# A change to a kernel

A Trainium2 kernel in raw Bass. Each change is traced through the code before it is run; then its result is given, and at the end why.

## The inputs

From the reference program:

~~~python
kernel_name = 'mk_gnn_preln_d1_gnn_r8_1a0c58'
_drawn_inputs = setup_inputs
def setup_inputs(seed: int=0):
    np.random.seed(seed)
    _w = jnp.asarray
    def _rec_inputs():
        import jax
        import jax.numpy as jnp
        _gk = jax.random.key(seed)
        x = -0.0003713 + 1 * jax.random.normal(jax.random.fold_in(_gk, 1), (12500, 128), jnp.float32)
        _s = jax.random.randint(jax.random.fold_in(_gk, 2), (100000,), 0, 12500, jnp.int32)
        _d = jax.random.randint(jax.random.fold_in(_gk, 3), (100000,), 0, 12500, jnp.int32)
        _loop = jnp.arange(12500, dtype=jnp.int32)
        src = jnp.concatenate([_s, _d, _loop])
        dst = jnp.concatenate([_d, _s, _loop])
        _o = jnp.argsort(dst, stable=True)
        src = src[_o]
        dst = dst[_o]
        return (x, src, dst)
    x, src, dst = _rec_inputs()
    def _L0_gnn_setup():
        import jax, jax.numpy as jnp
        import numpy as np
        N_NODES = 12500
        N_EDGES = 75000
        H = 128
        NUM_STEPS = 5
        key = jax.random.key(seed)
        ks = jax.random.split(key, 8)
        s = 0.05
        return {'x': jax.random.normal(ks[0], (N_NODES, H), dtype=jnp.float32), 'edge_index': jax.random.randint(ks[1], (2, N_EDGES), 0, N_NODES, dtype=jnp.int64), 'W_msg': jax.random.normal(ks[2], (H, H), dtype=jnp.float32) * s, 'b_msg': jax.random.normal(ks[3], (H,), dtype=jnp.float32) * s, 'W_ih': jax.random.normal(ks[4], (3 * H, H), dtype=jnp.float32) * s, 'W_hh': jax.random.normal(ks[5], (3 * H, H), dtype=jnp.float32) * s, 'b_ih': jax.random.normal(ks[6], (3 * H,), dtype=jnp.float32) * s, 'b_hh': jax.random.normal(ks[7], (3 * H,), dtype=jnp.float32) * s}
    _L0_gnn_all = _L0_gnn_setup()
    _L0_gnn_in = {k: v for k, v in _L0_gnn_all.items() if k in ('W_msg', 'b_msg', 'W_ih', 'W_hh', 'b_ih', 'b_hh')}
    del _L0_gnn_all
    return {'x': x, 'src': src, 'dst': dst, 'L0_gnn_W_msg': _L0_gnn_in['W_msg'], 'L0_gnn_b_msg': _L0_gnn_in['b_msg'], 'L0_gnn_W_ih': _L0_gnn_in['W_ih'], 'L0_gnn_W_hh': _L0_gnn_in['W_hh'], 'L0_gnn_b_ih': _L0_gnn_in['b_ih'], 'L0_gnn_b_hh': _L0_gnn_in['b_hh']}
def setup_inputs(seed=0):
    import zlib
    import numpy as np
    out = dict(_drawn_inputs(seed))
    spreads = {}
    factors = {}
    for name, (base, spread) in spreads.items():
        noise = np.random.default_rng([zlib.crc32(name.encode()), seed]).standard_normal(out[name].shape)
        drawn = base * np.exp(spread * noise) if base else spread * noise
        out[name] = jnp.asarray(drawn.astype(out[name].dtype))
    for name, factor in factors.items():
        out[name] = (out[name] * factor).astype(out[name].dtype)
    return out
~~~

## The kernel

This version passes the check below. Parts that the changes do not touch are left out, as marked.

~~~python
from contextlib import ExitStack
import concourse.bass as bass
from concourse import mybir
ALU = mybir.AluOpType
ACT = mybir.ActivationFunctionType
AX_X = mybir.AxisListType.X
F32 = mybir.dt.float32
F16 = mybir.dt.float16
BF16 = mybir.dt.bfloat16
I32 = mybir.dt.int32
U16 = mybir.dt.uint16
P = 128
STEPS = 5
CHUNK = 512
# ... lines 15 to 22 left out
def build_fast(nc, ctx, flag_out, x, src, dst, W_msg, b_msg, W_ih, W_hh, b_ih, b_hh, out):
    N, H = x.shape
# ... lines 25 to 27 left out
    NPAD = NCH * CHUNK
    NT = -(-N // P)
    HALF = CHUNK // 2
    assert 0 < N - (NCH - 1) * CHUNK < HALF
    ND = NCH // 2
    NG = NCH - ND
    NH = 2 * NG - 1
    K = -(-E // (P * 2 * SC_HALF)) * 2 * SC_HALF
    FULL = E // K
    REM = E - FULL * K
    assert FULL == P - 1 and REM > 0
    OWN = CHUNK // P
    DT = NT + OWN
    SETS = 6
    TS = 6
    HT = SETS * TS
    G0 = ND * DT
# ... lines 45 to 50 stand in the diff
    DSETS = 2 * SETS
    TAIL = NT - DSETS * UNITS
    assert 0 < TAIL <= 2 and NT <= P
    RING = 3
    UW = UNITS * CHUNK
    HB = 8
# ... lines 57 to 71 left out
    def sem(name):
        return ctx.enter_context(nc.semaphore("fast_" + name))
    def step_sem(name):
        steps_only[name] = ctx.enter_context(nc.semaphore(name))
        return steps_only[name]
    with ExitStack() as mem:
        def sb(name, shape, dt):
            return mem.enter_context(nc.sbuf_tensor("f_" + name, shape, dt))
# ... lines 80 to 83 left out
        ps_r = psum("ps_r", [P, CHUNK], F32)
        ps_z = psum("ps_z", [P, CHUNK], F32)
        ps_in = psum("ps_in", [P, CHUNK], F32)
        ps_hn = psum("ps_hn", [P, CHUNK], F32)
        ps_rows = psum("ps_rows", [P, 8 * P], F16)
        ps_deg = psum("ps_deg", [P, CHUNK], F32)
        room = sb("room", [P, NT * 2 * H // 2], I32)
        src_sb = room[:, 0:K]
# ... lines 92 to 97 stand in the diff
        loc_f = src_sb.bitcast(F32)
        win_f = dst_sb.bitcast(F32)
        ohs = room[:, 0:2 * 12 * CHUNK // 2].bitcast(F16)
        ohd = room[:, 12 * CHUNK:12 * CHUNK + 2 * 12 * P // 2].bitcast(F16)
        stage = room[:, 8192:8192 + UW].bitcast(F16)
        hr = room[:].bitcast(F16)
        room2 = sb("room2", [P, (RING * UW + TAIL * CHUNK) // 2], I32)
        key_b = room2[:, 0:K // 2].bitcast(BF16)
        mask = room2[:, K // 2:K].bitcast(U16)
        hots = room2[:, K:K + 4 * HB * P // 2].bitcast(BF16)
        hot_l = [hots[:, a * HB * P:(a + 1) * HB * P] for a in range(2)]
        hot_w = [hots[:, a * HB * P:(a + 1) * HB * P] for a in range(2, 4)]
# ... lines 110 to 116 stand in the diff
        loc_g = sb("loc_g", [P, NH * HT], F32)
        xg = sb("xg", [P, 2, LNT, P], F32)
        xflat = xg[:].rearrange("p a t k -> p (a t k)")
# ... lines 120 to 140 left out
        iota_f = sb("iota_f", [P, P], F32)
# ... lines 142 to 144 left out
        ident_h = sb("ident_h", [P, P], F16)
        early_o = OH[:].bitcast(F32)
        before = early_o[:, 0:P]
# ... lines 148 to 155 stand in the diff
        at_winT = early_g[:, 2 * REL * NT:2 * REL * NT + REL * P].rearrange("p (k q) -> p k q", k=REL)
        tb = sb("tb", [P, 4, ND], F32)
        small = sb("small", [P, 8], F32)
        bad = sb("bad", [P, 8], F32)
        flag_sb = sb("flag_sb", [1, 1], I32)
        w_at = 2 * REL * NT + REL * P
# ... lines 162 to 185 left out
        zeros_ready = sem("zeros_ready")
        zeros_stored = sem("zeros_stored")
        weights_loaded = sem("weights_loaded")
        iota_done = sem("iota_done")
        dve_step = sem("dve_step")
        keys_counted = sem("keys_counted")
# ... lines 192 to 201 left out
        key_masked = sem("key_masked")
        key_ranked = sem("key_ranked")
        key_placed = sem("key_placed")
        key_carried = sem("key_carried")
        pos_ready = sem("pos_ready")
# ... lines 207 to 212 stand in the diff
        hot_used = sem("hot_used")
        deg_parts = sem("deg_parts")
# ... lines 215 to 227 left out
        w_turned = sem("w_turned")
        w_copied = sem("w_copied")
# ... lines 230 to 236 stand in the diff
        tail_loaded = step_sem("tail_loaded")
        dense_done = step_sem("dense_done")
        tails_done = step_sem("tails_done")
        rows_loaded = step_sem("rows_loaded")
        deg9_loaded = [sem("deg9_loaded_0"), sem("deg9_loaded_1")]
        idx_loaded = [step_sem(f"idx_loaded_{i}") for i in range(SETS)]
        gathered = [[step_sem(f"gathered_{a}_{j}") for j in range(TS)] for a in range(RING)]
        oh_ready = step_sem("oh_ready")
        sets_done = step_sem("sets_done")
        agg_done = step_sem("agg_done")
        s_ready = step_sem("s_ready")
        gates_done = step_sem("gates_done")
        rz_ready = step_sem("rz_ready")
        t_done = step_sem("t_done")
        t2_ready = step_sem("t2_ready")
        n_ready = step_sem("n_ready")
        upd_step = step_sem("upd_step")
        h_ready = step_sem("h_ready")
        rows_turned = step_sem("rows_turned")
        rows_copied = step_sem("rows_copied")
        fin_rows = [step_sem("fin_rows_0"), step_sem("fin_rows_1")]
        fin_ready = step_sem("fin_ready")
        out_stored = step_sem("out_stored")
# ... lines 260 to 269 left out
        def build_sets(eng, one):
            one(0, 0, UNITS, 0)
            with eng.Fori(0, (DSETS - 2) // 2) as bb:
                one(bb * 2 + 1, bb * (2 * UNITS) + UNITS + OWN, UNITS, 1)
                one(bb * 2 + 2, bb * (2 * UNITS) + 2 * UNITS + OWN, UNITS, 0)
            one(DSETS - 1, (DSETS - 1) * UNITS + OWN, UNITS, 1)
            one(DSETS, DSETS * UNITS + OWN, TAIL, 2)
        def gathered_chunk(mi):
            return (mi + ND) % (ND + 1) + ND
        def unit_tiles(b, v):
# ... lines 280 to 292 stand in the diff
            at = g * LNT * P
            sp.dma_start(hrows[at:at + LNT * P, :].rearrange("(t p) k -> p t k", p=P),
# ... lines 295 to 300 left out
        def _(sp):
# ... lines 302 to 314 left out
            sp.wait_ge(zeros_ready, 1)
            zeros = hT[:].bitcast(F16)
            sp.dma_start(hrows[NPAD:2 * NPAD, :].rearrange("(p r) k -> p (r k)", p=P), zeros).then_inc(zeros_stored, 16)
            sp.dma_start(hrows[NT * P:NPAD, :].rearrange("(p r) k -> p (r k)", p=P),
                         zeros[:, 0:(NPAD - NT * P) // P * 2 * H]).then_inc(zeros_stored, 16)
# ... lines 320 to 345 left out
            fast = sp.value_load(flag_sb[0:1, 0:1], min_val=0, max_val=1)
            with sp.If(fast > 0):
# ... lines 348 to 354 stand in the diff
                            sp.sem_inc(stage_free[1], 1)
# ... lines 356 to 364 stand in the diff
                        if b is not 0:
                            if par:
                                sp.wait_ge(a_stored[0], mi * (8 * DSETS) + (b + 1) * 8)
                            else:
                                sp.wait_ge(a_stored[1], mi * (8 * DSETS) + b * 8)
                            sp.sem_inc(stage_free[1 - par], 1)
                    build_sets(sp, one)
                def load_idx(i, h_next, par):
                    at = (par * (NH * HT) + h_next * HT + i * TS).with_bounds(max_val=2 * NH * HT - TS)
                    sp.dma_start(idx_slot[:, i * TS:(i + 1) * TS], idx_tab[:, bass.ds(at, TS)]).then_inc(idx_loaded[i], 16)
                def next_idx(h, i):
                    for j in range(TS):
                        sp.wait_ge(gathered[i % RING][j], h * 32 + (16 * (i // RING + 1) - 32))
                    sp.sem_inc(sp_turns, 1)
                    load_idx(i, (h + (NH - 1)) % NH, (h // NH) % 2)
                def load_a(number, slot):
                    at = ((number % (ND * DSETS)) * P).with_bounds(max_val=(ND * DSETS - 1) * P)
                    sp.dma_start(a_ring[:, slot * UW:(slot + 1) * UW], adj[bass.ds(at, P), :]).then_inc(a_loaded[slot], 16)
                for i in range(SETS):
                    sp.dma_start(idx_slot[:, i * TS:(i + 1) * TS], idx_tab[:, (NH - 1) * HT + i * TS:(NH - 1) * HT + (i + 1) * TS]).then_inc(idx_loaded[i], 16)
                for i in range(2):
                    sp.dma_start(a_ring[:, i * UW:(i + 1) * UW], adj[i * P:(i + 1) * P, :]).then_inc(a_loaded[i], 16)
                with sp.Fori(0, STEPS) as s:
                    sp.wait_ge(rows_stored, s * (16 * NCH) + 16 * NLN)
                    sp.sem_inc(sp_turns, 1)
# ... lines 390 to 396 left out
                    with sp.Fori(0, ND) as mi:
                        q = s * NCH + mi * 2 + 2
                        sp.wait_ge(tails_done, s * ND + mi + 1)
                        sp.sem_inc(sp_turns, 1)
                        sp.dma_start(a_tail, adj_tail[bass.ds(mi * P, P), :]).then_inc(tail_loaded, 16)
                        for half in range(2):
                            for i in range(SETS):
                                a = s * (ND * DSETS) + mi * DSETS + half * SETS + i
                                sp.wait_ge(dense_done, a + 1)
                                sp.sem_inc(sp_turns, 1)
                                load_a(a + 2, (i + 2) % RING)
                                next_idx(s * NH + mi * 2 + (half + 2), i)
                            if half == 0:
                                sp.wait_ge(gates_done, q - 1)
                                sp.sem_inc(sp_turns, 1)
# ... lines 412 to 414 left out
                for i in range(2):
                    sp.wait_ge(a_loaded[i], 16 * (STEPS * ND * DSETS // RING + 1))
                for i in range(SETS):
                    sp.wait_ge(idx_loaded[i], 16 * (STEPS * NH + 1))
                par = STEPS % 2
# ... lines 420 to 432 left out
        def _(pool):
            nc.gpsimd.iota(iota_i[:], pattern=[[1, CHUNK]], base=0, channel_multiplier=0).then_inc(iota_done, 1)
            nc.gpsimd.iota(part_i[:], pattern=[[0, 1]], base=0, channel_multiplier=1).then_inc(iota_done, 1)
            pool.wait_ge(rec_filled, 16)
            with pool.Fori(1, TURNS + 1) as i:
                for h in range(2):
                    pool.wait_ge(slots_filled[h], i)
                    pool.sem_inc(pool_turns, 1)
# ... lines 441 to 447 left out
            with pool.If(fast > 0):
                with pool.Fori(0, STEPS) as s:
                    pool.wait_ge(rows_stored, s * (16 * NCH) + 16 * NLN)
                    with pool.Fori(s * NH + 1, s * NH + (NH + 1)) as h:
                        for i in range(SETS):
                            pool.wait_ge(sets_done, h * SETS + (i + 2 - SETS))
                            pool.wait_ge(idx_loaded[i], h * 16)
                            pool.sem_inc(pool_turns, 1)
                            for j in range(TS):
                                k, m = (i % RING) * TS + j, i * TS + j
                                nc.gpsimd.indirect_dma_start(
                                    G[:, k * 2 * H:(k + 1) * 2 * H], None, hrows,
                                    bass.IndirectOffsetOnAxis(ap=idx_slot[:, m:m + 1], axis=0)
                                    ).then_inc(gathered[i % RING][j], 16)
        @block.scalar
        def _(act):
            def fill_half(i, h, wait):
# ... lines 465 to 469 left out
                nc.scalar.copy(sc_rec[:, lo_c:hi_c], rec[:, bass.ds(col, SC_HALF)]).then_inc(slots_filled[h], 1)
            for seg in range(len(CUTS) - 1):
                first, last = CUTS[seg] // (2 * SC_HALF), CUTS[seg + 1] // (2 * SC_HALF)
                act.wait_ge(pos_ready, seg + 1)
# ... lines 474 to 476 left out
                with act.Fori(max(first, 1), last) as i:
# ... lines 478 to 481 left out
                nc.scalar.activation(std[:], mv[:, :, 1], ACT.Sqrt).then_inc(std_ready, 1)
            act.wait_ge(flag_ready, 1)
# ... lines 484 to 490 stand in the diff
                            act.wait_ge(stage_free[2], mi + 1)
# ... lines 492 to 502 stand in the diff
                    nc.scalar.mul(to, bank[:], 1.0 / SCALE).then_inc(s_ready, 1)
                def gates(q):
                    act.wait_ge(gates_done, q)
                    act.wait_ge(h_ready, q)
                    nc.scalar.activation(r_sb, ps_r[:], ACT.Sigmoid, bias=bsum[:, 0:1])
                    nc.scalar.activation(z_sb, ps_z[:], ACT.Sigmoid, bias=bsum[:, 1:2]).then_inc(rz_ready, 1)
# ... lines 509 to 511 left out
                def rows(q, s, c):
                    act.wait_ge(rows_turned, q + 1)
                    act.wait_ge(rows_stored, q * 16 + (16 * NLN - 16))
                    nc.scalar.copy(rowbuf, ps_rows[:]).then_inc(rows_copied, 1)
                    act.wait_ge(rows_copied, q + 1)
                    at = ((s + 1) % 2) * NPAD + c * CHUNK
                    act.dma_start(hrows[bass.ds(at, CHUNK), :].rearrange("(b p) k -> p b k", p=P),
                                  rowbuf.rearrange("p (b k) -> p b k", k=2 * H)).then_inc(rows_stored, 16)
# ... lines 520 to 530 left out
                with act.Fori(0, STEPS) as s:
                    scale_sum(s * NCH + 1, ps_g, S_g)
                    pair(s, 0, True)
                    with act.Fori(1, ND) as mi:
                        pair(s, mi, False)
                    gates(s * NCH + NCH)
                    rows(s * NCH + (NCH - 1), s, ND - 1)
                    new(s * NCH + NCH)
                    rows(s * NCH + NCH, s, NCH - 2)
# ... lines 540 to 547 stand in the diff
                pe.matmul(ps_hn[0:NT, 0:ND], lhsT=past_win[:, k, :], rhs=cnt[:, k:ND * REL:REL], start=(k == 0), stop=(k == REL - 1))
            pe.matmul(ps_deg[:, 0:1], lhsT=after1, rhs=small[:, 0:1], start=True, stop=True).then_inc(prefix_ready, 1)
            for k in range(REL):
                mm = pe.transpose(ps_d[0:NT, k * P:(k + 1) * P], at_win[:, k, :], ident[:])
            mm.then_inc(windows_turned, 1)
            pe.wait_ge(slots_based, 1)
            for k in range(REL):
                mm = pe.matmul(ps_g[:, k * ND:(k + 1) * ND], lhsT=at_winT[0:NT, k, :], rhs=tb[0:NT, 3, :], start=True, stop=True)
            mm.then_inc(base_picked, 1)
            pe.wait_ge(bad_ready, 1)
            pe.matmul(ps_deg[:, 0:8], lhsT=ones_f, rhs=bad[:], start=True, stop=True).then_inc(bad_summed, 1)
# ... lines 559 to 566 left out
            pe.matmul(ps_hn[0:1, 0:3 * P], lhsT=bmsg_sb[:, 0:1], rhs=wihT[:], start=True, stop=True).then_inc(w_turned, 1)
            pe.sem_inc(hot_used, 2)
# ... lines 569 to 576 left out
            pe.matmul(ps_r[0:NW, 0:P], lhsT=zeros_h[0:1, 0:NW], rhs=zeros_h[:, 0:P], start=False, stop=True).then_inc(hot_used, 1)
# ... lines 578 to 584 left out
            pe.wait_ge(lnT_copied, NT)
# ... lines 586 to 589 left out
            with pe.If(fast > 0):
                pe.sem_inc(sets_done, 4)
                pe.sem_inc(dense_done, 1)
                pe.sem_inc(tails_done, 1)
                pe.sem_inc(rows_turned, 1)
                with pe.Fori(0, ND) as mi:
                    def one(b, tile0, units, par):
# ... lines 597 to 606 stand in the diff
                                mm = pe.matmul(unit_bank(v, par)[:], lhsT=ohd[:, k * P:(k + 1) * P], rhs=ohs[:, k * CHUNK:(k + 1) * CHUNK],
                                               start=(n == 0), stop=(n == len(tiles) - 1))
                            mm.then_inc(unit_built, 1)
# ... lines 610 to 623 left out
                def gather_tile(h, i, j, half):
                    k = (i % RING) * TS + j
                    yield_to = ps_g[:, half * HALF:(half + 1) * HALF]
                    pe.wait_ge(gathered[i % RING][j], h)
# ... lines 628 to 630 left out
                def gates(q, S, d9, loads, c):
# ... lines 632 to 642 left out
                    pe.matmul(ps_hn[:], lhsT=whhT[:, w], rhs=h_c, start=True, stop=True)
                    pe.matmul(ps_in[:], lhsT=wfT[:, w], rhs=S, start=True, stop=False)
                    pe.matmul(ps_in[:], lhsT=c9[:, w], rhs=d_c, start=False, stop=True).then_inc(gates_done, 1)
                def turn(q):
                    pe.wait_ge(h_ready, q + 1)
                    pe.wait_ge(rows_copied, q)
                    for b in range(4):
# ... lines 650 to 657 stand in the diff
                    q = s * NCH + mi * 2 + 2
                    open_bank(ps_d)
                    pe.wait_ge(s_ready, q - 1)
                    open_bank(ps_g)
                    for half in range(2):
                        h = s * NH + mi * 2 + (half + 2)
                        for i in range(SETS):
                            a3 = s * (ND * DSETS // RING) + mi * (DSETS // RING) + (half * SETS + i) // RING
                            pe.wait_ge(oh_ready, h * SETS + (i - SETS + 1))
                            pe.wait_ge(a_loaded[i % RING], a3 * 16 + 16)
# ... lines 668 to 688 left out
                with pe.Fori(0, STEPS) as s:
# ... lines 690 to 698 left out
                    pe.sem_inc(pe_turns, 1)
# ... lines 700 to 706 left out
        def _(dve):
# ... lines 708 to 710 left out
                ins.then_inc(dve_step, 1)
                dve.wait_ge(dve_step, done[0])
# ... lines 713 to 722 stand in the diff
            nc.vector.tensor_copy(iota_b[:], iota_i[:, 0:P])
            link(nc.vector.tensor_copy(part_f[:], part_i[:]))
            link(nc.vector.tensor_copy(iota_f[:], iota_i[:, 0:P]))
            nc.vector.tensor_scalar(ident[:], iota_f[:], part_f[:, 0:1], None, ALU.is_equal)
            nc.vector.tensor_scalar(ident_h[:], iota_f[:], part_f[:, 0:1], None, ALU.is_equal)
            nc.vector.tensor_scalar(after1, iota_f[:], 1.0, part_f[:, 0:1], ALU.add, ALU.is_equal)
            nc.vector.tensor_scalar(before, iota_f[:], part_f[:, 0:1], None, ALU.is_gt)
            link(nc.vector.tensor_scalar(tb[:, 0, :], iota_f[:, 0:ND], -float(OWN), part_f[:, 0:1], ALU.mult, ALU.add))
# ... lines 731 to 753 left out
            link(nc.vector.tensor_tensor(key_b, tmp_f, pos, ALU.add))
# ... lines 755 to 759 left out
            link(nc.vector.tensor_copy(loc_f, tmp_i))
            for k in range(REL):
# ... lines 762 to 771 stand in the diff
                last = nc.vector.tensor_copy(at_winT[0:NT, k, :], ps_d[0:NT, k * P:(k + 1) * P])
            link(last)
            dve.wait_ge(prefix_ready, 1)
# ... lines 775 to 781 stand in the diff
            link(nc.vector.tensor_scalar(bad[:, 3:4], bad[:, 3:4], -float(HT * P), None, ALU.add))
            link(nc.vector.tensor_tensor(bad[:, 4:5], small[:, 1:2], ps_deg[:, 0:1], ALU.subtract))
# ... lines 784 to 788 left out
            cnt3 = cnt[:, 0:ND * REL].rearrange("p (c k) -> p c k", k=REL)
# ... lines 790 to 794 left out
            halves = base[:, ND * REL:NKEY]
            link(nc.vector.scalar_tensor_tensor(out=halves, in0=iota_f[:, 0:NH], scalar=float(HT * P), in1=halves, op0=ALU.mult, op1=ALU.add))
            link(nc.vector.tensor_scalar(halves, halves, float(G0 * P), None, ALU.add))
            dve.wait_ge(bad_summed, 1)
            link(nc.vector.tensor_reduce(small[:, 7:8], ps_deg[:, 0:8], AX_X, ALU.add))
# ... lines 800 to 818 stand in the diff
                link(nc.vector.tensor_scalar(pos_i[:, cols], pos_i[:, cols], P - 1, None, ALU.bitwise_and))
                link(nc.vector.scalar_tensor_tensor(out=pos[:, cols], in0=pos_i[:, cols], scalar=float(T), in1=tmp_i[:, cols],
# ... lines 821 to 826 stand in the diff
            dve.wait_ge(w_turned, 2)
            nc.vector.tensor_copy(wfT[:], ps_in[:, 0:3 * P]).then_inc(w_copied, 1)
            link(nc.vector.tensor_copy(cdeg, ps_hn[0:1, 0:3 * P]))
# ... lines 830 to 843 left out
            dve.wait_ge(hot_used, K // HB + 3)
# ... lines 845 to 852 left out
            for g in range(NLN):
# ... lines 854 to 860 left out
                dve.sem_inc(var_ready, 1)
# ... lines 862 to 873 left out
                for t in range(LNT):
                    n = g * LNT + t
                    dve.wait_ge(lnT_ready, n + 1)
                    nc.vector.tensor_copy(hT[:, n * P:(n + 1) * P], (ps_d, ps_g)[n % 2][:, 0:P]).then_inc(lnT_copied, 1)
            dve.sem_inc(w_copied, 1)
# ... lines 879 to 885 left out
            link(nc.vector.tensor_scalar(idx_tab[:, NH * HT:2 * NH * HT], idx_tab[:, 0:NH * HT], float(NPAD), None, ALU.add))
            dve.drain().then_inc(tables_ready, 1)
# ... lines 888 to 894 stand in the diff
                    def hots(b, tile0, units, par):
                        slot0 = (par % 2) * 12
                        for v in range(units):
                            for t in unit_tiles(b, v):
                                k = slot0 + t
                                col = (mi * DT + tile0 + t).with_bounds(max_val=G0 - 1)
# ... lines 901 to 923 stand in the diff
                    dve.wait_ge(sets_done, n + 1)
                    for j in range(TS):
                        k = (i % RING) * TS + j
                        col = ((h + (NH - 2)) % NH) * HT + (i * TS + j)
                        ins = nc.vector.tensor_scalar(OH[:, k * HALF:(k + 1) * HALF], iota_h[:, half * HALF:(half + 1) * HALF],
                                                      loc_g[:, bass.ds(col, 1)], None, ALU.is_equal)
                    ins.then_inc(oh_ready, 1)
                def update(q, c):
# ... lines 932 to 936 left out
                    nc.vector.tensor_tensor(t_sb[:], ps_in[:], t_sb[:], ALU.add).then_inc(t2_ready, 1)
# ... lines 938 to 986 left out
def build_general(nc, ctx, steps_only, verdict, x, src, dst, W_msg, b_msg, W_ih, W_hh, b_ih, b_hh, out):
    N, H = x.shape
# ... lines 989 to 991 left out
    NPAD = NCH * CHUNK
    NT = -(-N // P)
    K = -(-E // (P * 2 * SC_HALF)) * 2 * SC_HALF
# ... lines 995 to 1007 left out
    with ExitStack() as mem:
        def sb(name, shape, dt):
            return mem.enter_context(nc.sbuf_tensor(name, shape, dt))
        def psum(name, shape, dt):
            return mem.enter_context(nc.psum_tensor(name, shape, dt))
        def sem(name):
            return steps_only[name] if name in steps_only else ctx.enter_context(nc.semaphore(name))
        ps_agg = psum("ps_agg", [P, 2 * CHUNK], F32)
        ps_r = psum("ps_r", [P, CHUNK], F32)
        ps_z = psum("ps_z", [P, CHUNK], F32)
        ps_in = psum("ps_in", [P, CHUNK], F32)
        ps_hn = psum("ps_hn", [P, CHUNK], F32)
        ps_rows = psum("ps_rows", [P, 8 * P], F16)
        ps_deg = psum("ps_deg", [P, CHUNK], F32)
# ... lines 1022 to 1029 left out
        pos = mid[:, 0:K].bitcast(F32)
# ... lines 1031 to 1034 left out
        mask = sb("mask", [P, K], U16)
# ... lines 1036 to 1041 left out
        iota_f = sb("iota_f", [P, P], F32)
# ... lines 1043 to 1046 left out
        before = sb("before", [P, P], F32)
        ones_f = sb("ones_f", [P, P], F32)
        ones_h = sb("ones_h", [P, 1], F16)
        zeros_h = sb("zeros_h", [1, CHUNK], F16)
        cnt = sb("cnt", [P, NCH], F32)
        base = sb("base", [P, NCH], F32)
# ... lines 1053 to 1068 left out
        hT = sb("hT", [P, NPAD], F32)
# ... lines 1070 to 1091 left out
        zeros_ready = sem("zeros_ready")
# ... lines 1093 to 1095 left out
        iota_done = sem("iota_done")
# ... lines 1097 to 1164 left out
        def _(sp):
# ... lines 1166 to 1168 left out
            with sp.If(fast < 1):
# ... lines 1170 to 1175 left out
                sp.wait_ge(zeros_ready, 1)
                zeros = hT[:].bitcast(F16)
                sp.dma_start(hrows[NPAD:2 * NPAD, :].rearrange("(p r) k -> p (r k)", p=P), zeros).then_inc(zeros_stored, 16)
                sp.dma_start(hrows[NT * P:NPAD, :].rearrange("(p r) k -> p (r k)", p=P),
                             zeros[:, 0:(NPAD - NT * P) // P * 2 * H]).then_inc(zeros_stored, 16)
# ... lines 1181 to 1211 left out
                par = STEPS % 2
# ... lines 1213 to 1225 left out
        def _(pool):
            pool.wait_ge(verdict_loaded, 16)
            fast = pool.value_load(verdict_sb[0:1, 0:1], min_val=0, max_val=1)
            with pool.If(fast < 1):
                nc.gpsimd.iota(iota_i[:], pattern=[[1, CHUNK]], base=0, channel_multiplier=0).then_inc(iota_done, 1)
                nc.gpsimd.iota(part_i[:], pattern=[[0, 1]], base=0, channel_multiplier=1).then_inc(iota_done, 1)
                pool.wait_ge(iota_done, 2)
# ... lines 1233 to 1240 left out
                with pool.Fori(1, K // (2 * SC_HALF) + 1) as i:
                    for h in range(2):
                        pool.wait_ge(slots_filled[h], i)
                        pool.sem_inc(pool_turns, 1)
# ... lines 1245 to 1252 left out
                with pool.Fori(0, STEPS) as s:
                    pool.wait_ge(rows_stored, s * (16 * NCH) + 16 * NLN)
                    first = pool.snap(s * total * 8)
                    with pool.Fori(first + 8 * ISETS, first + total * 8 + 8 * ISETS, 8 * ISETS) as v:
                        for i in range(ISETS):
                            pool.wait_ge(sets_done, (v // 8) + i)
                            pool.wait_ge(idx_loaded[i], v // 2)
                            pool.sem_inc(pool_turns, 1)
# ... lines 1261 to 1266 left out
        def _(act):
            act.wait_ge(verdict_loaded, 16)
            fast = act.value_load(verdict_sb[0:1, 0:1], min_val=0, max_val=1)
            with act.If(fast < 1):
                def fill_half(i, h, wait):
# ... lines 1272 to 1276 left out
                    nc.scalar.copy(sc_rec[:, lo_c:hi_c], rec[:, bass.ds(col, SC_HALF)]).then_inc(slots_filled[h], 1)
# ... lines 1278 to 1294 left out
                def gates(q):
# ... lines 1296 to 1298 left out
                    nc.scalar.activation(z_sb, ps_z[:], ACT.Sigmoid, bias=bsum[:, 1:2]).then_inc(rz_ready, 1)
# ... lines 1300 to 1302 left out
                def rows(q, s, c):
                    act.wait_ge(rows_turned, q + 1)
                    act.wait_ge(rows_stored, q * 16 + (16 * NLN - 16))
                    nc.scalar.copy(rowbuf, ps_rows[:]).then_inc(rows_copied, 1)
                    act.wait_ge(rows_copied, q + 1)
                    at = ((s + 1) % 2) * NPAD + c * CHUNK
                    act.dma_start(hrows[bass.ds(at, CHUNK), :].rearrange("(b p) k -> p b k", p=P),
                                  rowbuf.rearrange("p (b k) -> p b k", k=2 * H)).then_inc(rows_stored, 16)
                act.sem_inc(rows_copied, 1)
# ... lines 1312 to 1327 left out
        def _(pe):
            pe.wait_ge(verdict_loaded, 16)
            fast = pe.value_load(verdict_sb[0:1, 0:1], min_val=0, max_val=1)
            with pe.If(fast < 1):
                pe.sem_inc(sets_done, 5)
                pe.sem_inc(rows_turned, 1)
                pe.wait_ge(counts_ready, 1)
                pe.matmul(ps_r[:, 0:NCH], lhsT=ones_f[:], rhs=cnt[:], start=True, stop=True)
                pe.matmul(ps_z[:, 0:NCH], lhsT=before[:], rhs=cnt[:], start=True, stop=True).then_inc(prefix_ready, 1)
# ... lines 1337 to 1344 left out
                pe.matmul(ps_hn[0:1, 0:3 * P], lhsT=bmsg_sb[:, 0:1], rhs=wihT[:], start=True, stop=True).then_inc(w_turned, 1)
# ... lines 1346 to 1354 left out
                pe.wait_ge(lnT_copied, NT)
# ... lines 1356 to 1379 left out
                def gates(q, c, before=True):
# ... lines 1381 to 1384 left out
                    cols = bass.ds(c * CHUNK, CHUNK)
# ... lines 1386 to 1394 left out
                    pe.matmul(ps_in[:], lhsT=cdeg[0:1, w], rhs=d_c, start=False, stop=True).then_inc(gates_done, 1)
# ... lines 1396 to 1402 left out
                pe.sem_inc(s_ready, 1)
# ... lines 1404 to 1419 left out
        def _(dve):
            dve.wait_ge(verdict_loaded, 16)
            fast = dve.value_load(verdict_sb[0:1, 0:1], min_val=0, max_val=1)
            with dve.If(fast < 1):
# ... lines 1424 to 1431 left out
                dve.sem_inc(h_ready, 1)
# ... lines 1433 to 1435 left out
                nc.vector.memset(hT[:], 0.0).then_inc(zeros_ready, 1)
                dve.wait_ge(iota_done, 2)
# ... lines 1438 to 1443 left out
                nc.vector.memset(pos, 0.0).then_inc(pos_cleared, 1)
# ... lines 1445 to 1450 left out
                with dve.Fori(0, NCH) as b:
                    nc.vector.tensor_scalar(mask[:], chunk_b[:], iota_f[:, bass.ds(b, 1)], None, ALU.is_equal).then_inc(mask_step, 1)
                    dve.wait_ge(mask_step, b + 1)
                    nc.vector.tensor_reduce(cnt[:, bass.ds(b, 1)], mask[:], AX_X, ALU.add).then_inc(rank_step, 1)
# ... lines 1455 to 1474 left out
                with dve.Fori(1, NCH + 1) as b:
                    nc.vector.tensor_scalar(mask[:], chunk_b[:], iota_f[:, bass.ds(b - 1, 1)], None, ALU.is_equal).then_inc(chunk_masked, 1)
                    dve.wait_ge(chunk_masked, b)
                    nc.vector.tensor_tensor_scan(scan, mask[:], mask[:], base[:, bass.ds(b - 1, 1)], ALU.add, ALU.max).then_inc(chunk_ranked, 1)
                    dve.wait_ge(pos_cleared, 1)
                    dve.wait_ge(chunk_ranked, b)
                    nc.vector.copy_predicated(pos, mask[:], scan).then_inc(chunk_placed, 1)
# ... lines 1482 to 1486 left out
                nc.vector.tensor_copy(pos_i, pos).then_inc(pos_ready, 1)
                dve.wait_ge(w_turned, 1)
                nc.vector.tensor_copy(wihT[:], ps_in[:, 0:3 * P])
                nc.vector.tensor_copy(whhT[:], ps_hn[:, 0:3 * P]).then_inc(w_copied, 1)
                dve.wait_ge(w_turned, 2)
                nc.vector.tensor_copy(wfT[:], ps_in[:, 0:3 * P])
                nc.vector.tensor_copy(cdeg[:], ps_hn[0:1, 0:3 * P]).then_inc(w_copied, 1)
                nc.vector.tensor_tensor(bsum[:], bih_sb[:], bhh_sb[:], ALU.add).then_inc(w_copied, 1)
                loaded = [0, 0]
                for g in range(NLN):
# ... lines 1497 to 1503 left out
                    dve.sem_inc(var_ready, 1)
# ... lines 1505 to 1538 left out
                def update(q, c):
# ... lines 1540 to 1544 left out
                    nc.vector.tensor_tensor(t_sb[:], ps_in[:], t_sb[:], ALU.add).then_inc(t2_ready, 1)
# ... lines 1546 to 1597 left out
~~~

## The check

Each version is built for the chip and then run in the instruction-level simulator with its race detector on. The run must end, and the outputs must be finite and agree with the reference within bounds. A version can fail by a data race, a semaphore race, a deadlock, NaN or inf, wrong values, a read of memory that it has not written, or a refusal by the build. The simulator fills memory that was never written with NaN and refuses most reads of bytes that still belong to an earlier tile.

## Change 1, to the kernel above

~~~diff
--- before.py
+++ after.py
@@ -45,6 +45,7 @@
     T = G0 + NH * HT
     REL = 3
     NKEY = ND * REL + NH
+    PAIRS = -(-NKEY // 2)
     CUTS = [0, K // 8, K // 4, K // 2, K]
     TURNS = K // (2 * SC_HALF)
     UNITS = 8
@@ -92,6 +93,7 @@
         dst_sb = room[:, K:2 * K]
         tmp_i = room[:, 2 * K:3 * K]
         tmp_f = room[:, 3 * K:4 * K].bitcast(F32)
+        tmp_f2 = room[:, 7 * K:7 * K + K // 2].bitcast(F32)
         pos = room[:, 4 * K:5 * K].bitcast(F32)
         pos_i = room[:, 5 * K:6 * K]
         rec = room[:, 6 * K:7 * K]
@@ -110,7 +112,9 @@
         a_ring = room2[:, 0:RING * UW // 2].bitcast(F16)
         a_tail = room2[:, RING * UW // 2:].bitcast(F16)
         st_tail = room[:, 7680:7680 + TAIL * CHUNK // 2].bitcast(F16)
-        assert K + 2 * HB * P <= (RING * UW) // 2 and 12 * CHUNK + 12 * P <= 7680 and 7680 + TAIL * CHUNK // 2 <= 8192 and 8192 + UW <= NT * H
+        both = room2[:, K:K + K // 2].bitcast(U16)
+        mask2 = room2[:, K + 2 * HB * P:K + 2 * HB * P + K // 2].bitcast(U16)
+        assert 7 * K + K // 2 <= NT * H and K + 2 * HB * P + K // 2 <= (RING * UW) // 2 and 12 * CHUNK + 12 * P <= 7680 and 7680 + TAIL * CHUNK // 2 <= 8192 and 8192 + UW <= NT * H
         hT = sb("hT", [P, NPAD], F32)
         rec_sb = sb("rec_sb", [P, T], I32)
         idx_tab = sb("idx_tab", [P, 2 * NH * HT], I32)
@@ -148,8 +152,8 @@
         after1 = early_o[:, P:2 * P]
         ones_f = early_o[:, 2 * P:3 * P]
         zeros_h = sb("zeros_h", [1, CHUNK], F16)
-        cnt = sb("cnt", [P, NKEY], F32)
-        base = sb("base", [P, NKEY], F32)
+        cnt = sb("cnt", [P, 2 * PAIRS], F32)
+        base = sb("base", [P, 2 * PAIRS], F32)
         early_g = G[:].bitcast(F32)
         at_win = early_g[:, 0:REL * NT].rearrange("p (k j) -> p k j", k=REL)
         past_win = early_g[:, REL * NT:2 * REL * NT].rearrange("p (k j) -> p k j", k=REL)
@@ -207,6 +211,7 @@
         slots_filled = [sem("slots_filled_0"), sem("slots_filled_1")]
         scattered = [sem("scattered_0"), sem("scattered_1")]
         pool_turns = sem("pool_turns")
+        dve_turns = sem("dve_turns")
         sp_turns = step_sem("sp_turns")
         pe_turns = step_sem("pe_turns")
         hot_ready = sem("hot_ready")
@@ -230,7 +235,6 @@
         set_hot = step_sem("set_hot")
         unit_built = step_sem("unit_built")
         evac_act = step_sem("evac_act")
-        evac_dve = step_sem("evac_dve")
         stage_free = [sem("stage_free_0"), sem("stage_free_1"), sem("stage_free_2")]
         a_stored = [sem("a_stored_0"), sem("a_stored_1"), sem("a_stored_2")]
         a_loaded = [sem(f"a_loaded_{i}") for i in range(RING)]
@@ -280,13 +284,10 @@
             if b is 0:
                 return [2 * v, 2 * v + 1] if v < OWN else [v + OWN]
             return [v]
-        ACT_UNITS = list(range(UNITS - 1))
-        ACT_CHUNK = DSETS * len(ACT_UNITS) + TAIL
-        DVE_CHUNK = DSETS * (UNITS - len(ACT_UNITS))
         def unit_bank(v, par):
             if par == 2:
                 return (ps_d, ps_g)[v]
-            return (ps_r, ps_z, ps_in, ps_hn)[v % 4] if v in ACT_UNITS else ps_deg
+            return (ps_r, ps_z, ps_in, ps_hn)[v % 4]
         block = mem.enter_context(nc.Block())
         def store_ln(sp, g):
             sp.wait_ge(ln_rows_ready, g + 1)
@@ -348,7 +349,7 @@
                 with sp.Fori(0, ND) as mi:
                     def one(b, tile0, units, par):
                         if par == 2:
-                            sp.wait_ge(evac_act, mi * ACT_CHUNK + ACT_CHUNK + 3)
+                            sp.wait_ge(evac_act, mi * NT + (NT + 4))
                             sp.sem_inc(sp_turns, 1)
                             sp.dma_start(adj_tail[bass.ds(mi * P, P), :], st_tail).then_inc(a_stored[2], 16)
                             sp.wait_ge(a_stored[1], mi * (8 * DSETS) + 8 * DSETS)
@@ -356,9 +357,7 @@
                             sp.wait_ge(a_stored[2], mi * 16 + 16)
                             sp.sem_inc(stage_free[2], 1)
                             return
-                        sp.wait_ge(evac_act, mi * ACT_CHUNK + b * len(ACT_UNITS) + (len(ACT_UNITS) + 3))
-                        sp.sem_inc(sp_turns, 1)
-                        sp.wait_ge(evac_dve, mi * DVE_CHUNK + b * (UNITS - len(ACT_UNITS)) + (UNITS - len(ACT_UNITS) + 1))
+                        sp.wait_ge(evac_act, mi * NT + b * UNITS + (UNITS + 4))
                         sp.sem_inc(sp_turns, 1)
                         at = ((mi * DSETS + b) * P).with_bounds(max_val=(ND * DSETS - 1) * P)
                         sp.dma_start(adj[bass.ds(at, P), :], stage[:, par * UW:(par + 1) * UW]).then_inc(a_stored[par], 16)
@@ -484,7 +483,7 @@
             fast = act.value_load(flag_sb[0:1, 0:1], min_val=0, max_val=1)
             with act.If(fast > 0):
                 act.sem_inc(rows_copied, 1)
-                act.sem_inc(evac_act, 3)
+                act.sem_inc(evac_act, 4)
                 with act.Fori(0, ND) as mi:
                     def one(b, tile0, units, par):
                         if par == 2:
@@ -492,11 +491,10 @@
                         else:
                             act.wait_ge(stage_free[par], mi * (DSETS // 2) + (b - par) // 2 + 1)
                         for v in range(units):
-                            if v in ACT_UNITS:
-                                act.wait_ge(unit_built, mi * NT + b * UNITS + (v + 1))
-                                to = st_tail[:, v * CHUNK:(v + 1) * CHUNK] if par == 2 else \
-                                    stage[:, par * UW + v * CHUNK:par * UW + (v + 1) * CHUNK]
-                                nc.scalar.copy(to, unit_bank(v, par)[:]).then_inc(evac_act, 1)
+                            act.wait_ge(unit_built, mi * NT + b * UNITS + (v + 1))
+                            to = st_tail[:, v * CHUNK:(v + 1) * CHUNK] if par == 2 else \
+                                stage[:, par * UW + v * CHUNK:par * UW + (v + 1) * CHUNK]
+                            nc.scalar.copy(to, unit_bank(v, par)[:]).then_inc(evac_act, 1)
                     build_sets(act, one)
                 def scale_sum(q, bank, to):
                     act.wait_ge(agg_done, q)
@@ -540,8 +538,8 @@
         @block.tensor
         def _(pe):
             pe.wait_ge(counts_ready, 1)
-            pe.matmul(ps_r[:, 0:NKEY], lhsT=ones_f, rhs=cnt[:], start=True, stop=True)
-            pe.matmul(ps_z[:, 0:NKEY], lhsT=before, rhs=cnt[:], start=True, stop=True)
+            pe.matmul(ps_r[:, 0:NKEY], lhsT=ones_f, rhs=cnt[:, 0:NKEY], start=True, stop=True)
+            pe.matmul(ps_z[:, 0:NKEY], lhsT=before, rhs=cnt[:, 0:NKEY], start=True, stop=True)
             for k in range(REL):
                 pe.matmul(ps_in[0:NT, 0:ND], lhsT=at_win[:, k, :], rhs=cnt[:, k:ND * REL:REL], start=(k == 0), stop=(k == REL - 1))
             for k in range(REL):
@@ -597,10 +595,7 @@
                         slot0 = (par % 2) * 12 if par != 2 else 0
                         pe.wait_ge(set_hot, mi * (DSETS + 1) + b + 1)
                         for v in range(units):
-                            if v in ACT_UNITS:
-                                pe.wait_ge(evac_act, mi * ACT_CHUNK + b * len(ACT_UNITS) + (v + 1))
-                            else:
-                                pe.wait_ge(evac_dve, mi * DVE_CHUNK + b + 1)
+                            pe.wait_ge(evac_act, mi * NT + b * UNITS + (v + 1))
                             tiles = unit_tiles(b, v)
                             for n, t in enumerate(tiles):
                                 k = slot0 + t
@@ -650,8 +645,7 @@
                         for a, part in enumerate((hi, lo)):
                             mm = pe.transpose(ps_rows[:, (2 * b + a) * P:(2 * b + a + 1) * P], part[:, b * P:(b + 1) * P], ident_h[:])
                     mm.then_inc(rows_turned, 1)
-                pe.wait_ge(evac_act, ND * ACT_CHUNK + 3)
-                pe.wait_ge(evac_dve, ND * DVE_CHUNK + 1)
+                pe.wait_ge(evac_act, ND * NT + 4)
                 pe.sem_inc(rz_ready, 1)
                 pe.sem_inc(t2_ready, 1)
                 def pair(s, mi, first):
@@ -713,10 +707,10 @@
             nc.vector.memset(src_sb[96:P, REM:K], PAD_NODE).then_inc(edges_padded, 1)
             nc.vector.memset(dst_sb[96:P, REM:K], N - 1).then_inc(edges_padded, 1)
             nc.vector.memset(rec_sb[:], NO_NODE).then_inc(fill_ready, 1)
-            nc.vector.memset(hT[:], 0.0).then_inc(zeros_ready, 1)
             nc.vector.memset(ones_f, 1.0)
             nc.vector.memset(zeros_h[:], 0.0)
             nc.vector.memset(bad[:], 0.0)
+            nc.vector.memset(base[:], 0.0)
             nc.vector.memset(pos, 0.0)
             dve.wait_ge(iota_done, 2)
             nc.vector.tensor_copy(iota_h[:], iota_i[:])
@@ -762,10 +756,11 @@
                 link(nc.vector.tensor_scalar(small[:, 2 + k:3 + k], small[:, 0:1], float(k), None, ALU.add))
                 nc.vector.tensor_scalar(at_win[:, k, :], iota_f[:, 0:NT], small[:, 2 + k:3 + k], None, ALU.is_equal)
                 link(nc.vector.tensor_scalar(past_win[:, k, :], iota_f[:, 0:NT], small[:, 2 + k:3 + k], None, ALU.is_gt))
-            with dve.Fori(1, NKEY + 1) as b:
-                nc.vector.tensor_scalar(mask, key_b, iota_f[:, bass.ds(b - 1, 1)], 0.0, ALU.is_equal, ALU.add,
-                                        accum_out=cnt[:, bass.ds(b - 1, 1)]).then_inc(keys_counted, 1)
-                dve.wait_ge(keys_counted, b)
+            with dve.Fori(0, PAIRS) as b:
+                for a, m in enumerate((mask, both)):
+                    nc.vector.tensor_scalar(m, key_b, iota_f[:, bass.ds(b * 2 + a, 1)], 0.0, ALU.is_equal, ALU.add,
+                                            accum_out=cnt[:, bass.ds(b * 2 + a, 1)]).then_inc(keys_counted, 1)
+                dve.wait_ge(keys_counted, b * 2 + 2)
             dve.drain().then_inc(counts_ready, 1)
             dve.wait_ge(windows_turned, 1)
             for k in range(REL):
@@ -775,7 +770,7 @@
             link(nc.vector.tensor_tensor(tb[0:NT, 3, :], tb[0:NT, 2, :], ps_hn[0:NT, 0:ND], ALU.subtract))
             dve.drain().then_inc(slots_based, 1)
             pre = base[:, 0:ND * REL].rearrange("p (c k) -> p c k", k=REL)
-            nc.vector.tensor_copy(base[:], ps_z[:, 0:NKEY])
+            nc.vector.tensor_copy(base[:, 0:NKEY], ps_z[:, 0:NKEY])
             link(nc.vector.tensor_tensor(tb[0:NT, 1, :], ps_in[0:NT, 0:ND], tb[0:NT, 1, :], ALU.subtract))
             link(nc.vector.tensor_reduce(bad[0:NT, 2:3], tb[0:NT, 1, :], AX_X, ALU.max))
             link(nc.vector.tensor_reduce(bad[:, 3:4], ps_r[:, ND * REL:NKEY], AX_X, ALU.max))
@@ -800,19 +795,26 @@
             nc.vector.tensor_scalar(flag_sb[0:1, :], small[0:1, 7:8], 0.0, None, ALU.is_le).then_inc(flag_ready, 1)
             for seg in range(len(CUTS) - 1):
                 cols = slice(CUTS[seg], CUTS[seg + 1])
-                with dve.Fori(seg * NKEY + 1, (seg + 1) * NKEY + 1) as b:
-                    key = b - (seg * NKEY + 1)
-                    nc.vector.tensor_scalar(mask[:, cols], key_b[:, cols], iota_f[:, bass.ds(key, 1)], None, ALU.is_equal).then_inc(key_masked, 1)
-                    dve.wait_ge(key_masked, b)
-                    nc.vector.tensor_tensor_scan(tmp_f[:, cols], mask[:, cols], mask[:, cols], base[:, bass.ds(key, 1)],
-                                                 ALU.add, ALU.max).then_inc(key_ranked, 1)
-                    dve.wait_ge(iota_done, 2)
-                    dve.wait_ge(key_ranked, b)
-                    nc.vector.copy_predicated(pos[:, cols], mask[:, cols], tmp_f[:, cols]).then_inc(key_placed, 1)
-                    nc.vector.tensor_scalar(base[:, bass.ds(key, 1)], tmp_f[:, CUTS[seg + 1] - 1:CUTS[seg + 1]], 0.0, None,
-                                            ALU.add).then_inc(key_carried, 1)
-                    dve.wait_ge(key_placed, b)
-                    dve.wait_ge(key_carried, b)
+                width = CUTS[seg + 1] - CUTS[seg]
+                ranks = ((mask[:, cols], tmp_f[:, cols]), (mask2[:, 0:width], tmp_f2[:, 0:width]))
+                with dve.Fori(seg * PAIRS, (seg + 1) * PAIRS) as b:
+                    key = [b * 2 - 2 * seg * PAIRS, b * 2 - (2 * seg * PAIRS - 1)]
+                    for a, (m, r) in enumerate(ranks):
+                        nc.vector.tensor_scalar(m, key_b[:, cols], iota_f[:, bass.ds(key[a], 1)], None, ALU.is_equal).then_inc(key_masked, 1)
+                    for a, (m, r) in enumerate(ranks):
+                        dve.wait_ge(key_masked, b * 2 + (a + 1))
+                        nc.vector.tensor_tensor_scan(r, m, m, base[:, bass.ds(key[a], 1)], ALU.add, ALU.max).then_inc(key_ranked, 1)
+                    for a, (m, r) in enumerate(ranks):
+                        dve.wait_ge(key_ranked, b * 2 + (a + 1))
+                        dve.sem_inc(dve_turns, 1)
+                        if a:
+                            dve.wait_ge(key_placed, b * 2 + 1)
+                            dve.sem_inc(dve_turns, 1)
+                        nc.vector.copy_predicated(pos[:, cols], m, r).then_inc(key_placed, 1)
+                        nc.vector.tensor_scalar(base[:, bass.ds(key[a], 1)], r[:, width - 1:width], 0.0, None,
+                                                ALU.add).then_inc(key_carried, 1)
+                    dve.wait_ge(key_placed, b * 2 + 2)
+                    dve.wait_ge(key_carried, b * 2 + 2)
                 link(nc.vector.tensor_scalar(pos[:, cols], pos[:, cols], -1.0, 0.0, ALU.add, ALU.max))
                 link(nc.vector.tensor_scalar(pos_i[:, cols], pos[:, cols], float(P * T - 1), None, ALU.min))
                 link(nc.vector.tensor_scalar(tmp_i[:, cols], pos_i[:, cols], 7, None, ALU.logical_shift_right))
@@ -821,6 +823,7 @@
                                                     op0=ALU.mult, op1=ALU.add))
                 link(nc.vector.tensor_copy(pos_i[:, cols], pos[:, cols]))
                 dve.sem_inc(pos_ready, 1)
+            nc.vector.memset(hT[:], 0.0).then_inc(zeros_ready, 1)
             dve.wait_ge(w_turned, 1)
             nc.vector.tensor_copy(wihT[:], ps_in[:, 0:3 * P])
             nc.vector.tensor_copy(whhT[:], ps_hn[:, 0:3 * P]).then_inc(w_copied, 1)
@@ -888,7 +891,6 @@
             fast = dve.value_load(flag_sb[0:1, 0:1], min_val=0, max_val=1)
             with dve.If(fast > 0):
                 dve.sem_inc(h_ready, 1)
-                dve.sem_inc(evac_dve, 1)
                 for par in range(3):
                     dve.sem_inc(stage_free[par], 1)
                 with dve.Fori(0, ND) as mi:
@@ -901,23 +903,17 @@
                                 nc.vector.tensor_scalar(ohs[:, k * CHUNK:(k + 1) * CHUNK], iota_h[:], loc_d[:, bass.ds(col, 1)], None, ALU.is_equal)
                                 ins = nc.vector.tensor_scalar(ohd[:, k * P:(k + 1) * P], iota_h[:, 0:P], dst_d[:, bass.ds(col, 1)], None, ALU.is_equal)
                         ins.then_inc(set_hot, 1)
-                    def evac(b, par):
-                        dve.wait_ge(stage_free[par], mi * (DSETS // 2) + (b - par) // 2 + 1)
-                        for v in range(UNITS):
-                            if v not in ACT_UNITS:
-                                dve.wait_ge(unit_built, mi * NT + b * UNITS + (v + 1))
-                                nc.vector.tensor_copy(stage[:, par * UW + v * CHUNK:par * UW + (v + 1) * CHUNK],
-                                                      unit_bank(v, par)[:]).then_inc(evac_dve, 1)
+                    def built(b):
+                        dve.wait_ge(unit_built, mi * NT + b * UNITS + UNITS)
                     hots(0, 0, UNITS, 0)
                     with dve.Fori(0, (DSETS - 2) // 2) as bb:
                         hots(bb * 2 + 1, bb * (2 * UNITS) + UNITS + OWN, UNITS, 1)
-                        evac(bb * 2, 0)
+                        built(bb * 2)
                         hots(bb * 2 + 2, bb * (2 * UNITS) + 2 * UNITS + OWN, UNITS, 0)
-                        evac(bb * 2 + 1, 1)
+                        built(bb * 2 + 1)
                     hots(DSETS - 1, (DSETS - 1) * UNITS + OWN, UNITS, 1)
-                    evac(DSETS - 2, 0)
+                    built(DSETS - 2)
                     hots(DSETS, DSETS * UNITS + OWN, TAIL, 2)
-                    evac(DSETS - 1, 1)
                     dve.wait_ge(unit_built, mi * NT + NT)
                 def set_hots(h, i, half):
                     n = h * SETS + (i - SETS + 1)
~~~

### Trace

1. Hunks, in order:
- `PAIRS` is added; `NKEY` is unchanged.
- `tmp_f2` takes the end of `room`; `both` and `mask2` take parts of `room2`; an assert is replaced.
- `cnt` and `base` widen to `2 * PAIRS`.
- `dve_turns` is added and `evac_dve` removed.
- `ACT_UNITS` and its companions go; `unit_bank` uses four banks; `ps_deg` leaves the build phase.
- SP, ACT and PE counts on `evac_act` are rewritten.
- The prefix matmuls read `cnt[:, 0:NKEY]`.
- The `hT` memset moves after the key segments; `base` gains a memset.
- The counting loop and the rank loop process two keys per trip.
- DVE `evac` becomes `built`.

2. Sizes. N = 12500 gives NCH = 25, NPAD = 12800, NT = 98, ND = 12, NG = 13, NH = 25. NKEY = 36 + 25 = 61, so PAIRS = 31 and the new width is 62. E = 212500 and FULL = 127 force K between 1661 and 1673; K divides by 8 for the cuts, so K is 1664 or 1672. SC_HALF is not printed; 1664 is used, with 1672 as the worst case. DSETS = 12, UNITS = 8, TAIL = 2, UW = 4096.

3. Do the new views fit and stay apart? `room` has 98 × 128 = 12544 words. `tmp_f2` is 11648..12480, or 11704..12540 at K = 1672; both fit. `rec` ends at 7K, so there is no overlap with the early views. `both` is words 1664..2496 of `room2`, after `mask` (832..1664). It overlies `hots`. `mask2` starts at 1664 + 2048 = 3712 and ends at 4544, below 6144. The widest segment is K/2 = 832 elements, which `tmp_f2` holds as fp32 and `mask2` holds twice over as U16.

4. Can another phase write those bytes early? `hot_l` and `hot_w` overlay `both`, but the printed wait `dve.wait_ge(hot_used, K // HB + 3)` stands after the segments and the counting loop waits out every write to `both`. `stage` and `hr` overlay `tmp_f2`. ACT writes `stage` only behind `unit_built`, which PE raises behind `set_hot`, which DVE raises after the segments. `hr` also covers `pos` and `rec`, so its writers must already follow this phase; those lines are left out. `a_ring` over `mask2` is loaded after SP's build loop, which follows ACT's evacuation. This closes.

5. Counting loop. Trip b = 0 writes `cnt` columns 0 and 1, then `dve.wait_ge(keys_counted, b * 2 + 2)` waits for 2. Trip 15 writes 30 and 31 and waits for 32. Trip 30 writes 60 and 61 and waits for 62. `iota_f` has 128 columns. Each of the two instructions has its own mask and accumulator column. Column 61 is a phantom; PE reads only 0..60 and `counts_ready` hangs on a drain.

6. Does the phantom key read an unwritten base? `nc.vector.memset(base[:], 0.0)` fills column 61, and the later copy covers only 0:61. Printed keys run to 60 (36 + 24), so mask 61 is zero; the scan gives max(0 + 0, 0) = 0 and the predicated copy changes nothing. `halves` is `base[:, 36:61]`, 25 columns, matching NH. Lines 784-794 are partly left out; any full-width use there cannot be checked.

7. Rank loop indices. Segment 0, b = 0: keys 0 and 1. Segment 2, b = 62 + 10 = 72: 144 − 124 = 20 and 144 − 123 = 21. Segment 3, last b = 123: 246 − 186 = 60 and 246 − 185 = 61. Increments accumulate at two per trip over all segments, and b is cumulative, so the thresholds 2b+1 and 2b+2 match.

8. Same-engine hazards. The Trainium skill's Vector engine page says that DRAIN does not make a same-engine read-after-write safe, so each such dependence here needs a wait or an explicit drain. Mask to scan: `dve.wait_ge(key_masked, b * 2 + (a + 1))`. Scan to predicated copy and carry: `key_ranked` at the same value. The second copy modifies `pos` after the first: `dve.wait_ge(key_placed, b * 2 + 1)`. Next trip's writes to masks and ranks: `key_placed` and `key_carried` at 2b+2 stand at the trip's end, covering both readers. A next-segment scan of `base` column 0 follows `key_carried`. The only increments on these semaphores are DVE's own, in its queue order, so no other engine can satisfy a wait early. `dve_turns` is never waited on. The closing waits also protect `tmp_f2` and `mask2`, which a later segment reuses from column 0.

9. The moved memset: does SP block something DVE needs? SP waits on `zeros_ready` before its zero stores. Until the memset, DVE waits on edge loads, `iota_done`, `windows_turned`, `prefix_ready`, `base_picked` and `bad_summed`. The last four are printed in PE's stream after `counts_ready`, and `bad_summed` precedes the weight work. Pool raises `iota_done` before `rec_filled`. DVE's wait on `w_turned` comes after the memset. The edge loads are among SP lines 302-314 or elsewhere, left out; nothing printed places them after the zero stores. No printed cycle exists. ACT and Pool may stall in slot filling, but no segment wait in DVE depends on them.

10. Is `hT` still written before its readers and not overtaken? `lnT_copied` copies into `hT` follow the memset on DVE, with linked instructions between. Their protection against the zero store lies in omitted lines; the store and copy order on their own engines is unchanged. The pad columns are still zeroed once.

11. Evacuation count. Twelve sets of eight plus two make 98 = NT. With the initial 4, PE's unit n waits for `evac_act` ≥ n + 1, that is, unit n − 4 copied. Units 0..3 start immediately. Unit 4 in `ps_r` waits for unit 0; unit 7 in `ps_hn` waits for unit 3. Unit 96 uses `ps_d`. Unit 98 uses `ps_r`, last used by unit 92, and waits for unit 94; 99 waits for 95 while its bank was used by 93. The last chunk's unit 1175 waits for 1171, while `ps_g` was last used by 1077. No bank is reused early. ACT reading one bank meets PE in another.

12. Could unit 3, now free at the start, catch an older read of `ps_hn`? DVE read it as `cdeg` before raising `set_hot`, and PE waits on `set_hot` first. Closed.

13. SP: set b waits for mi·98 + 8b + 12, which is 4 plus all its eight units; b = 0 gives 12, b = 11 gives 100, tail gives 102. PE's exit wait is 1176 + 4 = 1180, the exact final value. All stage writes are now ACT's, under its `stage_free` wait, so the removed DVE wait leaves no writer unguarded.

14. One-hot slots. After `hots(1)`, `built(0)` waits for 8 before `hots(2)` reuses slot 0; `built(1)` waits for 16 before `hots(3)`. At the end the loop closes with `built(9)` before `hots(11)`, then `built(10)` before the tail in slot 0, then NT. ACT no longer needs DVE to drain a bank, so no cycle is added.

15. No fault follows from the printed lines. The riskiest access is the second predicated copy into `pos`, closed by `key_placed` at 2b+1; the four-bank reuse is closed by `evac_act` at n + 1. The remaining doubt is the omitted SP order around the later `zeros_ready`, and omitted uses of `base`. The forecast is a pass.

Verdict before the run: it passes the check (chance of passing: 85 in 100).

### Result

The version passed the check.

## Why change 1 passed

A near version read memory that it had not written, or went out of bounds:

~~~text
RuntimeError: Attempt to read data for sbuf tensor f_base (id: 34) accessed memory that's uninitialized
~~~

From that version to this one:

~~~diff
--- before.py
+++ after.py
@@ -711,4 +711,5 @@
             nc.vector.memset(zeros_h[:], 0.0)
             nc.vector.memset(bad[:], 0.0)
+            nc.vector.memset(base[:], 0.0)
             nc.vector.memset(pos, 0.0)
             dve.wait_ge(iota_done, 2)
~~~

The place where this could most easily break is the phantom key. `NKEY` is 36 + 25 = 61, so `PAIRS` is 31 and the paired rank loop also visits column 61. The scan there takes `base[:, bass.ds(key[a], 1)]` as its start, while the copy fills only `base[:, 0:NKEY]`, columns 0 to 60, and `halves` rewrites 36 to 60. `nc.vector.memset(base[:], 0.0)` is the printed line that writes column 61 before that scan; the carry writes it only afterwards.

The near version differs by that line alone, and its message names `f_base` as read while uninitialized. The reader is likely the scan of the first segment at b = 30, where `key[1]` is 61; the message names no instruction. The deciding rule, that unwritten bytes may as a rule not be read, comes from the check and the message.

With the memset, the mask for key 61 is empty if keys end at 60. The scan then yields zero, `copy_predicated` places nothing, and the carry writes zero back to column 61.

The other risk is the second copy into `pos`, held behind the first by `dve.wait_ge(key_placed, b * 2 + 1)`. Bank reuse is held by `evac_act`: with 4 preset, unit n waits until unit n − 4 is copied, and same-bank units lie at least four apart.

On a chip. No chip run of this version is shown, and a pass in the simulator leaves that open.

The trace in hindsight. The forecast was right. Step 6 decided it: it asked whether the phantom key reads an unwritten base and closed on the memset that the near version lacks. One detail of step 4 is false: `hot_w` does not overlay `both`, which ends at word 2496 of `room2` while `hot_w` starts at K + 1024 = 2688; only `hot_l` overlays it, and the step's conclusion stands. Recounted: 62 columns, last pair 60 and 61, four segments ending at b = 123, exit value 1176 + 4 = 1180. Step 2 took K as 1664 or 1672 without `SC_HALF`. Steps 4, 9 and 10 rested on left-out lines: the writers of `hr`, the order of the edge loads against SP's `zeros_ready` wait, and the guard between the zero store and the copies into `hT`. The run settles the doubts about a cycle and about unseen full-width uses of `base`, for the simulator.

To carry over. When a loop is paired and its odd count rounded up, trace the extra index through every array it reads, and find the line that writes that extra column before the first read, since the old fills still stop at the old count.
